# A change to a kernel

A Trainium2 kernel in raw Bass. Each change is traced through the code before it is run; then its result is given, and at the end why.

## The reference

~~~python
import numpy as np
import jax
import jax.numpy as jnp
def _softmax(x, axis=-1):
    return jax.nn.softmax(x, axis=axis)
def _gelu(x):
    return jax.nn.gelu(x, approximate=True)
def _silu(x):
    return jax.nn.silu(x)
def _sigmoid(x):
    return jax.nn.sigmoid(x)
def _layernorm(x, axis=-1, eps=1e-05):
    m = jnp.mean(x, axis=axis, keepdims=True)
    v = jnp.var(x, axis=axis, keepdims=True)
    return (x - m) / jnp.sqrt(v + eps)
def _scatter_add(tgt, idx, src, axis=0):
    return tgt.at[idx].add(src)
def _segment_sum(src, seg, n):
    return jax.ops.segment_sum(src, seg, n)
kernel_name = 'mk_xattn_seq_d1_seqx_r2_58c9fb'
def setup_inputs(seed: int=0):
    np.random.seed(seed)
    _w = jnp.asarray
    def _rec_inputs():
        import jax
        import jax.numpy as jnp
        _rk = jax.random.key(seed)
        x = -0.0003929 + 0.9999 * jax.random.normal(jax.random.fold_in(_rk, 1), (64, 512, 512), jnp.float32)
        _lenS = 512 - jax.random.randint(jax.random.fold_in(_rk, 7), (64,), 0, max(1, 512 // 4) + 1, jnp.int32)
        _lenS2 = 77 - jax.random.randint(jax.random.fold_in(_rk, 8), (64,), 0, max(1, 77 // 4) + 1, jnp.int32)
        _ctx_1024P = jax.random.normal(jax.random.fold_in(_rk, 11), (64, 16, 512), jnp.float32)
        _ctx_1024c = jax.random.dirichlet(jax.random.fold_in(_rk, 511), 0.3 * jnp.ones((16,), jnp.float32), (64, 77))
        _ctx_1024t = jnp.einsum('bsk,bkd->bsd', _ctx_1024c, _ctx_1024P)
        _ctx_1024t = _ctx_1024t * jax.lax.rsqrt(jnp.mean(jnp.square(_ctx_1024t)) + 1e-12) * 0.953939
        ctx_1024 = 2.81802e-05 + 1.00001 * (_ctx_1024t + 0.3 * jax.random.normal(jax.random.fold_in(_rk, 611), (64, 77, 512), jnp.float32))
        return (x, ctx_1024)
    x, ctx_1024 = _rec_inputs()
    def _L0_xattn_setup():
        import jax, jax.numpy as jnp
        import numpy as np
        B, SR, SF, D = (8, 1024, 1024, 512)
        key = jax.random.key(seed)
        k1, k2 = jax.random.split(key)
        H_real = jax.random.normal(k1, (B, SR, D), dtype=jnp.float32)
        H_fake = jax.random.normal(k2, (B, SF, D), dtype=jnp.float32)
        return {'H_real': H_real, 'H_fake': H_fake}
    _L0_xattn_all = _L0_xattn_setup()
    _L0_xattn_in = {k: v for k, v in _L0_xattn_all.items() if k in ()}
    del _L0_xattn_all
    return {'x': x, 'ctx_1024': ctx_1024}
def reference(x, ctx_1024):
    import jax
    import jax.numpy as jnp
    def _L0_xattn_ref(H_real, H_fake):
        import jax, jax.numpy as jnp
        import numpy as np
        B, SR, SF, D = (8, 1024, 1024, 512)
        scores = jnp.einsum('brd,bfd->brf', H_real, H_fake)
        weights = jax.nn.softmax(scores, axis=-1)
        context = jnp.einsum('brf,bfd->brd', weights, H_fake)
        return H_real + context
    x = _L0_xattn_ref(x, ctx_1024)
    return x
_drawn_inputs = setup_inputs
def setup_inputs(seed=0):
    import zlib
    import numpy as np
    out = dict(_drawn_inputs(seed))
    spreads = {}
    factors = {}
    for name, (base, spread) in spreads.items():
        noise = np.random.default_rng([zlib.crc32(name.encode()), seed]).standard_normal(out[name].shape)
        drawn = base * np.exp(spread * noise) if base else spread * noise
        out[name] = jnp.asarray(drawn.astype(out[name].dtype))
    for name, factor in factors.items():
        out[name] = (out[name] * factor).astype(out[name].dtype)
    return out
~~~

## The kernel

This version passes the check below.

~~~python
from contextlib import ExitStack
import concourse.bass as bass
from concourse import mybir
F32 = mybir.dt.float32
F32R = mybir.dt.float32r
ALU = mybir.AluOpType
ACT = mybir.ActivationFunctionType
AX = mybir.AxisListType
P = 128
UNROLL = 10
AHEAD = UNROLL - 3
DMA = 16
class Batch:
    def __init__(self, i, offset):
        assert offset >= 0
        self.index = i * UNROLL + offset
        self.slot = offset % UNROLL
        self.parity = offset % 2
        self.round = i + offset // UNROLL
        self.offset = offset
def cross_attention(nc, xT, ctxT, outT):
    B, _, C, R = xT.shape
    K = ctxT.shape[3]
    T = R // P
    assert UNROLL % 2 == 0 and 2 < AHEAD and C * R * 4 <= 4 * 2048
    PEEL = 2 + (B - 2) % UNROLL
    ROUNDS = (B - PEEL) // UNROLL
    with ExitStack() as stack:
        def sbuf(name, shape, dtype=F32):
            return stack.enter_context(nc.sbuf_tensor(name, shape, dtype))
        def psum(name, shape):
            return stack.enter_context(nc.psum_tensor(name, shape, F32))
        def semaphore(name):
            return stack.enter_context(nc.semaphore(name))
        x_sb = [sbuf(f"x_sb{s}", [P, C, R]) for s in range(UNROLL)]
        ctxT_sb = [sbuf(f"ctxT_sb{s}", [P, C, K]) for s in range(UNROLL)]
        identity = sbuf("identity", [P, P])
        neg_max = [sbuf(f"neg_max{s}", [P, T]) for s in range(2)]
        exps = [sbuf(f"exps{s}", [P, T, K]) for s in range(2)]
        row_sum = [sbuf(f"row_sum{s}", [P, T]) for s in range(2)]
        inv_sum = [sbuf(f"inv_sum{s}", [P, T]) for s in range(2)]
        probs = [sbuf(f"probs{s}", [P, T, K]) for s in range(2)]
        pT_high = [sbuf(f"pT_high{s}", [K, R], F32R) for s in range(2)]
        pT_low = [sbuf(f"pT_low{s}", [K, R], F32R) for s in range(2)]
        ctx_high = [sbuf(f"ctx_high{s}", [K, C * P], F32R) for s in range(2)]
        ctx_low = [sbuf(f"ctx_low{s}", [K, C * P], F32R) for s in range(2)]
        scores = [psum(f"scores{s}", [P, 512]) for s in range(2)]
        pT_ps = psum("pT_ps", [P, 512])
        ctx_ps = psum("ctx_ps", [P, 512])
        context = [psum(f"context{c}", [P, R]) for c in range(C)]
        x_loaded = [semaphore(f"x_loaded{s}") for s in range(UNROLL)]
        ctx_loaded = [semaphore(f"ctx_loaded{s}") for s in range(UNROLL)]
        stored = [semaphore(f"stored{s}") for s in range(UNROLL)]
        identity_zeroed = semaphore("identity_zeroed")
        identity_ready = semaphore("identity_ready")
        scores_ready = semaphore("scores_ready")
        neg_max_ready = semaphore("neg_max_ready")
        exps_ready = semaphore("exps_ready")
        inv_sum_ready = semaphore("inv_sum_ready")
        probs_ready = semaphore("probs_ready")
        pT_ready = semaphore("pT_ready")
        ctx_turned = semaphore("ctx_turned")
        pT_high_ready = semaphore("pT_high_ready")
        pT_low_ready = semaphore("pT_low_ready")
        ctx_high_ready = semaphore("ctx_high_ready")
        ctx_low_ready = semaphore("ctx_low_ready")
        context_ready = semaphore("context_ready")
        chunk_added = semaphore("chunk_added")
        def tiles(bank):
            return bank[:, 0:T * K].rearrange("p (t k) -> p t k", t=T)
        def steps(engine, step):
            for t in range(PEEL):
                step(0, t)
            with engine.Fori(0, ROUNDS) as i:
                for u in range(UNROLL):
                    step(i, PEEL + u)
            for t in range(B, B + 2):
                step(0, t)
        block = stack.enter_context(nc.Block())
        @block.sync
        def _(sp):
            def load(b):
                sp.dma_start(ctxT_sb[b.slot][:], ctxT[b.index]).then_inc(ctx_loaded[b.slot], DMA)
                sp.dma_start(x_sb[b.slot][:], xT[b.index]).then_inc(x_loaded[b.slot], DMA)
            def step(i, t):
                if t >= 2:
                    b = Batch(i, t - 2)
                    sp.wait_ge(chunk_added, b.index * C + C)
                    sp.dma_start(outT[b.index], x_sb[b.slot][:]).then_inc(stored[b.slot], DMA)
                if UNROLL <= t + AHEAD < B:
                    b = Batch(i, t + AHEAD)
                    sp.wait_ge(stored[b.slot], b.round * DMA)
                    load(b)
            for t in range(UNROLL):
                load(Batch(0, t))
            for t in range(PEEL):
                step(0, t)
            with sp.Fori(0, ROUNDS - 1) as i:
                for u in range(UNROLL):
                    step(i, PEEL + u)
            for t in range(B - UNROLL, B + 2):
                step(0, t)
            for s in range(UNROLL):
                sp.wait_ge(stored[s], len(range(s, B, UNROLL)) * DMA)
        @block.gpsimd
        def _(pool):
            nc.gpsimd.memset(identity[:], 0.0).then_inc(identity_zeroed, 1)
            pool.wait_ge(identity_zeroed, 1)
            nc.gpsimd.affine_select(out=identity[:], in_=identity[:], compare_op=ALU.not_equal, fill=1.0,
                                    base=0, pattern=[[-1, P]], channel_multiplier=1).then_inc(identity_ready, 1)
            def step(i, t):
                if t < B:
                    b = Batch(i, t)
                    pool.wait_ge(inv_sum_ready, b.index + 1)
                    if t >= 2:
                        pool.wait_ge(pT_ready, b.index - 1)
                    nc.gpsimd.tensor_tensor(probs[b.parity][:], exps[b.parity][:],
                                            inv_sum[b.parity][:].unsqueeze(2).to_broadcast([P, T, K]),
                                            ALU.mult).then_inc(probs_ready, 1)
            steps(pool, step)
        @block.tensor
        def _(pe):
            pe.wait_ge(identity_ready, 1)
            def score(b):
                pe.wait_ge(ctx_loaded[b.slot], b.round * DMA + DMA)
                pe.wait_ge(x_loaded[b.slot], b.round * DMA + DMA)
                if b.offset >= 2:
                    pe.wait_ge(exps_ready, b.index - 1)
                for t in range(T):
                    for c in range(C):
                        last = nc.tensor.matmul(tiles(scores[b.parity])[:, t, :],
                                                x_sb[b.slot][:, c, t * P:(t + 1) * P],
                                                ctxT_sb[b.slot][:, c, :], start=(c == 0), stop=(c == C - 1))
                last.then_inc(scores_ready, 1)
            def turn(b):
                if b.offset >= 1:
                    pe.wait_ge(ctx_low_ready, b.index)
                for c in range(C):
                    last = nc.tensor.transpose(ctx_ps[0:K, c * P:(c + 1) * P], ctxT_sb[b.slot][:, c, :],
                                               identity[:])
                last.then_inc(ctx_turned, 1)
                pe.wait_ge(probs_ready, b.index + 1)
                if b.offset >= 1:
                    pe.wait_ge(pT_low_ready, b.index)
                for t in range(T):
                    last = nc.tensor.transpose(pT_ps[0:K, t * P:(t + 1) * P], probs[b.parity][:, t, :],
                                               identity[:])
                last.then_inc(pT_ready, 1)
            def attend(b):
                pe.wait_ge(pT_low_ready, b.index + 1)
                pe.wait_ge(ctx_low_ready, b.index + 1)
                s = b.parity
                for c in range(C):
                    if b.offset >= 1:
                        pe.wait_ge(chunk_added, b.index * C - C + c + 1)
                    chunk = slice(c * P, (c + 1) * P)
                    nc.tensor.matmul(context[c][:], ctx_high[s][:, chunk], pT_high[s][:], start=True, stop=False)
                    nc.tensor.matmul(context[c][:], ctx_high[s][:, chunk], pT_low[s][:], start=False, stop=False)
                    nc.tensor.matmul(context[c][:], ctx_low[s][:, chunk], pT_high[s][:], start=False,
                                     stop=True).then_inc(context_ready, 1)
            def step(i, t):
                if t < B:
                    score(Batch(i, t))
                if 1 <= t < B + 1:
                    turn(Batch(i, t - 1))
                if t >= 2:
                    attend(Batch(i, t - 2))
            steps(pe, step)
        @block.scalar
        def _(act):
            def step(i, t):
                if 1 <= t < B + 1:
                    b = Batch(i, t - 1)
                    s = b.parity
                    act.wait_ge(ctx_turned, b.index + 1)
                    if t >= 3:
                        act.wait_ge(context_ready, b.index * C - C)
                    nc.scalar.activation(ctx_high[s][:], ctx_ps[0:K, :], ACT.Copy).then_inc(ctx_high_ready, 1)
                    act.wait_ge(pT_ready, b.index + 1)
                    nc.scalar.activation(pT_high[s][:], pT_ps[0:K, :], ACT.Copy).then_inc(pT_high_ready, 1)
                if t < B:
                    b = Batch(i, t)
                    s = b.parity
                    act.wait_ge(neg_max_ready, b.index + 1)
                    if t >= 2:
                        act.wait_ge(probs_ready, b.index - 1)
                    for r in range(T):
                        last = nc.scalar.activation(exps[s][:, r, :], tiles(scores[s])[:, r, :], ACT.Exp,
                                                    bias=neg_max[s][:, r:r + 1],
                                                    accum_out=row_sum[s][:, r:r + 1])
                    last.then_inc(exps_ready, 1)
            steps(act, step)
        @block.vector
        def _(dve):
            def add(b, c):
                dve.wait_ge(context_ready, b.index * C + c + 1)
                x = x_sb[b.slot][:, c, :]
                nc.vector.tensor_tensor(x, context[c][:], x, ALU.add).then_inc(chunk_added, 1)
            def low(b, bank, high, low_part, high_ready, done):
                dve.wait_ge(high_ready, b.index + 1)
                nc.vector.tensor_tensor(low_part[b.parity][:], bank[0:K, :], high[b.parity][:].bitcast(F32),
                                        ALU.subtract).then_inc(done, 1)
            def step(i, t):
                if t < B:
                    b = Batch(i, t)
                    dve.wait_ge(scores_ready, b.index + 1)
                    if t >= 2:
                        dve.wait_ge(exps_ready, b.index - 1)
                    nc.vector.tensor_reduce(neg_max[b.parity][:], tiles(scores[b.parity]), AX.X, ALU.max,
                                            negate=True).then_inc(neg_max_ready, 1)
                if 1 <= t < B + 1:
                    b = Batch(i, t - 1)
                    if t >= 3:
                        dve.wait_ge(context_ready, b.index * C - C)
                    low(b, ctx_ps, ctx_high, ctx_low, ctx_high_ready, ctx_low_ready)
                    low(b, pT_ps, pT_high, pT_low, pT_high_ready, pT_low_ready)
                if t >= 2:
                    for c in range(C):
                        add(Batch(i, t - 2), c)
                if t < B:
                    b = Batch(i, t)
                    dve.wait_ge(exps_ready, b.index + 1)
                    if t >= 2:
                        dve.wait_ge(probs_ready, b.index - 1)
                    nc.vector.reciprocal(inv_sum[b.parity][:], row_sum[b.parity][:]).then_inc(inv_sum_ready, 1)
            steps(dve, step)
def kernel(x, ctx_1024):
    import numpy as np
    import concourse.bacc as bacc
    from concourse.bass_utils import run_bass_kernel_spmd
    B, R, D = x.shape
    K = ctx_1024.shape[1]
    C = D // P
    xT = np.ascontiguousarray(np.asarray(x).reshape(B, R, C, P).transpose(0, 3, 2, 1))
    ctxT = np.ascontiguousarray(np.asarray(ctx_1024).reshape(B, K, C, P).transpose(0, 3, 2, 1))
    nc = bacc.Bacc("TRN2", target_bir_lowering=False, num_devices=1)
    xT_dram = nc.dram_tensor("xT", xT.shape, F32, kind="ExternalInput").ap()
    ctxT_dram = nc.dram_tensor("ctxT", ctxT.shape, F32, kind="ExternalInput").ap()
    outT_dram = nc.dram_tensor("outT", xT.shape, F32, kind="ExternalOutput").ap()
    cross_attention(nc, xT_dram, ctxT_dram, outT_dram)
    result = run_bass_kernel_spmd(nc, [{"xT": xT, "ctxT": ctxT}], core_ids=[0])
    outT = result.results[0]["outT"]
    return np.ascontiguousarray(outT.transpose(0, 3, 2, 1)).reshape(B, R, D)
~~~

## The check

Each version is built for the chip and then run in the instruction-level simulator with its race detector on. The run must end, and the outputs must be finite and agree with the reference within bounds. A version can fail by a data race, a semaphore race, a deadlock, NaN or inf, wrong values, a read of memory that it has not written, or a refusal by the build. The simulator fills memory that was never written with NaN and refuses most reads of bytes that still belong to an earlier tile. The race detector takes semaphore waits and drains, with what follows from them, as order. Queue order serves between TensorE's matmuls and transposes, except in the row-tile case below; on another engine it does not order a compute instruction's write after an earlier compute instruction's read, whatever the distance. It also counts as data races, when nothing orders them, two engines on one PSUM bank and 32-partition quadrant, reads included; two matmuls from different row tiles of one tiling mode into one bank and quadrant; and two Pool instructions in which different Q7 cores both read or both write the same 16 partitions, the cores being counted from each operand's start partition. A wait on an engine's compute instruction covers its earlier compute instructions. Most reads of SBUF or PSUM bytes last written under another tensor's name are refused, padding included.

## Change 1, to the kernel above

~~~diff
--- before.py
+++ after.py
@@ -8,6 +8,7 @@
 AX = mybir.AxisListType
 P = 128
 UNROLL = 10
+Q = 32
 AHEAD = UNROLL - 3
 DMA = 16
 class Batch:
@@ -22,6 +23,8 @@
     B, _, C, R = xT.shape
     K = ctxT.shape[3]
     T = R // P
+    Z = K - 2 * Q
+    assert 0 < Z and 2 * Z <= Q and R == C * P
     assert UNROLL % 2 == 0 and 2 < AHEAD and C * R * 4 <= 4 * 2048
     PEEL = 2 + (B - 2) % UNROLL
     ROUNDS = (B - PEEL) // UNROLL
@@ -39,11 +42,10 @@
         exps = [sbuf(f"exps{s}", [P, T, K]) for s in range(2)]
         row_sum = [sbuf(f"row_sum{s}", [P, T]) for s in range(2)]
         inv_sum = [sbuf(f"inv_sum{s}", [P, T]) for s in range(2)]
-        probs = [sbuf(f"probs{s}", [P, T, K]) for s in range(2)]
-        pT_high = [sbuf(f"pT_high{s}", [K, R], F32R) for s in range(2)]
-        pT_low = [sbuf(f"pT_low{s}", [K, R], F32R) for s in range(2)]
-        ctx_high = [sbuf(f"ctx_high{s}", [K, C * P], F32R) for s in range(2)]
-        ctx_low = [sbuf(f"ctx_low{s}", [K, C * P], F32R) for s in range(2)]
+        probs = [sbuf(f"probs{s}", [P, T, P]) for s in range(2)]
+        ctx_cols = [sbuf(f"ctx_cols{s}", [P, C, P]) for s in range(2)]
+        pT = [[sbuf(f"pT{s}_{n}", [P, R], F32R) for n in range(2)] for s in range(2)]
+        ctx = [[sbuf(f"ctx{s}_{n}", [P, C * P], F32R) for n in range(2)] for s in range(2)]
         scores = [psum(f"scores{s}", [P, 512]) for s in range(2)]
         pT_ps = psum("pT_ps", [P, 512])
         ctx_ps = psum("ctx_ps", [P, 512])
@@ -53,28 +55,33 @@
         stored = [semaphore(f"stored{s}") for s in range(UNROLL)]
         identity_zeroed = semaphore("identity_zeroed")
         identity_ready = semaphore("identity_ready")
+        pads_zeroed = semaphore("pads_zeroed")
         scores_ready = semaphore("scores_ready")
         neg_max_ready = semaphore("neg_max_ready")
         exps_ready = semaphore("exps_ready")
         inv_sum_ready = semaphore("inv_sum_ready")
         probs_ready = semaphore("probs_ready")
-        pT_ready = semaphore("pT_ready")
+        ctx_cols_ready = semaphore("ctx_cols_ready")
+        probs_turned = semaphore("probs_turned")
         ctx_turned = semaphore("ctx_turned")
-        pT_high_ready = semaphore("pT_high_ready")
-        pT_low_ready = semaphore("pT_low_ready")
         ctx_high_ready = semaphore("ctx_high_ready")
         ctx_low_ready = semaphore("ctx_low_ready")
+        probs_high_ready = semaphore("probs_high_ready")
+        probs_low0_ready = semaphore("probs_low0_ready")
+        probs_low_ready = semaphore("probs_low_ready")
+        probs_stacked = semaphore("probs_stacked")
         context_ready = semaphore("context_ready")
         chunk_added = semaphore("chunk_added")
         def tiles(bank):
             return bank[:, 0:T * K].rearrange("p (t k) -> p t k", t=T)
-        def steps(engine, step):
+        def steps(engine, step, looks_ahead=False):
+            rounds = ROUNDS - 1 if looks_ahead else ROUNDS
             for t in range(PEEL):
                 step(0, t)
-            with engine.Fori(0, ROUNDS) as i:
+            with engine.Fori(0, rounds) as i:
                 for u in range(UNROLL):
                     step(i, PEEL + u)
-            for t in range(B, B + 2):
+            for t in range(PEEL + rounds * UNROLL, B + 2):
                 step(0, t)
         block = stack.enter_context(nc.Block())
         @block.sync
@@ -93,13 +100,7 @@
                     load(b)
             for t in range(UNROLL):
                 load(Batch(0, t))
-            for t in range(PEEL):
-                step(0, t)
-            with sp.Fori(0, ROUNDS - 1) as i:
-                for u in range(UNROLL):
-                    step(i, PEEL + u)
-            for t in range(B - UNROLL, B + 2):
-                step(0, t)
+            steps(sp, step, looks_ahead=True)
             for s in range(UNROLL):
                 sp.wait_ge(stored[s], len(range(s, B, UNROLL)) * DMA)
         @block.gpsimd
@@ -108,19 +109,40 @@
             pool.wait_ge(identity_zeroed, 1)
             nc.gpsimd.affine_select(out=identity[:], in_=identity[:], compare_op=ALU.not_equal, fill=1.0,
                                     base=0, pattern=[[-1, P]], channel_multiplier=1).then_inc(identity_ready, 1)
-            def step(i, t):
-                if t < B:
-                    b = Batch(i, t)
+            def arrange_ctx(b):
+                cols, source = ctx_cols[b.parity], ctxT_sb[b.slot]
+                nc.gpsimd.tensor_copy(cols[:, :, 0:K], source[:])
+                nc.gpsimd.tensor_copy(cols[:, :, K:K + Z], source[:, :, 2 * Q:K])
+                nc.gpsimd.tensor_copy(cols[:, :, 3 * Q:P], source[:, :, 0:Q]).then_inc(ctx_cols_ready, 1)
+            def normalise(b):
+                scale = inv_sum[b.parity][:].unsqueeze(2)
+                for cols, keys in ((slice(0, K), slice(0, K)), (slice(K, K + Z), slice(2 * Q, K)),
+                                   (slice(3 * Q, P), slice(0, Q))):
+                    source = exps[b.parity][:, :, keys]
+                    last = nc.gpsimd.tensor_tensor(probs[b.parity][:, :, cols], source,
+                                                   scale.to_broadcast(list(source.shape)), ALU.mult)
+                last.then_inc(probs_ready, 1)
+            def step(i, t):
+                if t + 1 < B:
+                    b = Batch(i, t + 1)
+                    pool.wait_ge(ctx_loaded[b.slot], b.round * DMA + DMA)
+                    if t >= 1:
+                        pool.wait_ge(ctx_turned, b.index - 1)
+                if t < B:
+                    b = Batch(i, t)
+                    if t >= 2:
+                        pool.wait_ge(probs_turned, b.index - 1)
                     pool.wait_ge(inv_sum_ready, b.index + 1)
-                    if t >= 2:
-                        pool.wait_ge(pT_ready, b.index - 1)
-                    nc.gpsimd.tensor_tensor(probs[b.parity][:], exps[b.parity][:],
-                                            inv_sum[b.parity][:].unsqueeze(2).to_broadcast([P, T, K]),
-                                            ALU.mult).then_inc(probs_ready, 1)
-            steps(pool, step)
+                    normalise(b)
+                if t + 1 < B:
+                    arrange_ctx(Batch(i, t + 1))
+            pool.wait_ge(ctx_loaded[0], DMA)
+            arrange_ctx(Batch(0, 0))
+            steps(pool, step, looks_ahead=True)
         @block.tensor
         def _(pe):
             pe.wait_ge(identity_ready, 1)
+            pe.wait_ge(pads_zeroed, 6)
             def score(b):
                 pe.wait_ge(ctx_loaded[b.slot], b.round * DMA + DMA)
                 pe.wait_ge(x_loaded[b.slot], b.round * DMA + DMA)
@@ -133,31 +155,30 @@
                                                 ctxT_sb[b.slot][:, c, :], start=(c == 0), stop=(c == C - 1))
                 last.then_inc(scores_ready, 1)
             def turn(b):
+                pe.wait_ge(ctx_cols_ready, b.index + 1)
                 if b.offset >= 1:
                     pe.wait_ge(ctx_low_ready, b.index)
                 for c in range(C):
-                    last = nc.tensor.transpose(ctx_ps[0:K, c * P:(c + 1) * P], ctxT_sb[b.slot][:, c, :],
+                    last = nc.tensor.transpose(ctx_ps[:, c * P:(c + 1) * P], ctx_cols[b.parity][:, c, :],
                                                identity[:])
                 last.then_inc(ctx_turned, 1)
                 pe.wait_ge(probs_ready, b.index + 1)
                 if b.offset >= 1:
-                    pe.wait_ge(pT_low_ready, b.index)
+                    pe.wait_ge(probs_stacked, b.index)
                 for t in range(T):
-                    last = nc.tensor.transpose(pT_ps[0:K, t * P:(t + 1) * P], probs[b.parity][:, t, :],
+                    last = nc.tensor.transpose(pT_ps[:, t * P:(t + 1) * P], probs[b.parity][:, t, :],
                                                identity[:])
-                last.then_inc(pT_ready, 1)
+                last.then_inc(probs_turned, 1)
             def attend(b):
-                pe.wait_ge(pT_low_ready, b.index + 1)
                 pe.wait_ge(ctx_low_ready, b.index + 1)
-                s = b.parity
+                pe.wait_ge(probs_stacked, b.index + 1)
                 for c in range(C):
                     if b.offset >= 1:
                         pe.wait_ge(chunk_added, b.index * C - C + c + 1)
-                    chunk = slice(c * P, (c + 1) * P)
-                    nc.tensor.matmul(context[c][:], ctx_high[s][:, chunk], pT_high[s][:], start=True, stop=False)
-                    nc.tensor.matmul(context[c][:], ctx_high[s][:, chunk], pT_low[s][:], start=False, stop=False)
-                    nc.tensor.matmul(context[c][:], ctx_low[s][:, chunk], pT_high[s][:], start=False,
-                                     stop=True).then_inc(context_ready, 1)
+                    for n in range(2):
+                        last = nc.tensor.matmul(context[c][:], ctx[b.parity][n][:, c * P:(c + 1) * P],
+                                                pT[b.parity][n][:], start=(n == 0), stop=(n == 1))
+                    last.then_inc(context_ready, 1)
             def step(i, t):
                 if t < B:
                     score(Batch(i, t))
@@ -168,16 +189,23 @@
             steps(pe, step)
         @block.scalar
         def _(act):
-            def step(i, t):
-                if 1 <= t < B + 1:
-                    b = Batch(i, t - 1)
-                    s = b.parity
-                    act.wait_ge(ctx_turned, b.index + 1)
-                    if t >= 3:
-                        act.wait_ge(context_ready, b.index * C - C)
-                    nc.scalar.activation(ctx_high[s][:], ctx_ps[0:K, :], ACT.Copy).then_inc(ctx_high_ready, 1)
-                    act.wait_ge(pT_ready, b.index + 1)
-                    nc.scalar.activation(pT_high[s][:], pT_ps[0:K, :], ACT.Copy).then_inc(pT_high_ready, 1)
+            def copy(out, in_):
+                return nc.scalar.activation(out, in_, ACT.Copy)
+            def split_high(b, t):
+                stack0, stack1 = ctx[b.parity]
+                act.wait_ge(ctx_turned, b.index + 1)
+                if t >= 3:
+                    act.wait_ge(context_ready, b.index * C - C)
+                copy(stack0[:], ctx_ps[:])
+                copy(stack1[3 * Q:P, :], ctx_ps[Q:2 * Q, :]).then_inc(ctx_high_ready, 1)
+                act.wait_ge(probs_turned, b.index + 1)
+                copy(pT[b.parity][1][:], pT_ps[:]).then_inc(probs_high_ready, 1)
+            def complete(b):
+                act.wait_ge(probs_low_ready, b.index + 1)
+                copy(pT[b.parity][0][0:K, :], pT_ps[0:K, :]).then_inc(probs_stacked, 1)
+            def step(i, t):
+                if 1 <= t < B + 1:
+                    split_high(Batch(i, t - 1), t)
                 if t < B:
                     b = Batch(i, t)
                     s = b.parity
@@ -189,17 +217,20 @@
                                                     bias=neg_max[s][:, r:r + 1],
                                                     accum_out=row_sum[s][:, r:r + 1])
                     last.then_inc(exps_ready, 1)
+                if 1 <= t < B + 1:
+                    complete(Batch(i, t - 1))
             steps(act, step)
         @block.vector
         def _(dve):
+            for s in range(2):
+                for tile in (probs[s][:, :, K + Z:3 * Q], ctx_cols[s][:, :, K + Z:3 * Q], ctx[s][1][2 * Q:3 * Q, :].bitcast(F32)):
+                    nc.vector.memset(tile, 0.0).then_inc(pads_zeroed, 1)
             def add(b, c):
                 dve.wait_ge(context_ready, b.index * C + c + 1)
                 x = x_sb[b.slot][:, c, :]
                 nc.vector.tensor_tensor(x, context[c][:], x, ALU.add).then_inc(chunk_added, 1)
-            def low(b, bank, high, low_part, high_ready, done):
-                dve.wait_ge(high_ready, b.index + 1)
-                nc.vector.tensor_tensor(low_part[b.parity][:], bank[0:K, :], high[b.parity][:].bitcast(F32),
-                                        ALU.subtract).then_inc(done, 1)
+            def low(out, value, high):
+                return nc.vector.tensor_tensor(out, value, high.bitcast(F32), ALU.subtract)
             def step(i, t):
                 if t < B:
                     b = Batch(i, t)
@@ -210,19 +241,32 @@
                                             negate=True).then_inc(neg_max_ready, 1)
                 if 1 <= t < B + 1:
                     b = Batch(i, t - 1)
+                    stack0, stack1 = ctx[b.parity]
                     if t >= 3:
                         dve.wait_ge(context_ready, b.index * C - C)
-                    low(b, ctx_ps, ctx_high, ctx_low, ctx_high_ready, ctx_low_ready)
-                    low(b, pT_ps, pT_high, pT_low, pT_high_ready, pT_low_ready)
-                if t >= 2:
-                    for c in range(C):
-                        add(Batch(i, t - 2), c)
+                    dve.wait_ge(ctx_high_ready, b.index + 1)
+                    low(stack1[0:K, :], ctx_ps[0:K, :], stack0[0:K, :]).then_inc(ctx_low_ready, 1)
+                if t >= 2:
+                    add(Batch(i, t - 2), 0)
+                if 1 <= t < B + 1:
+                    b = Batch(i, t - 1)
+                    stack0, stack1 = pT[b.parity]
+                    dve.wait_ge(probs_high_ready, b.index + 1)
+                    low(stack0[2 * Q:P, :], pT_ps[2 * Q:P, :], stack1[2 * Q:P, :]).then_inc(probs_low0_ready, 1)
+                if t >= 2:
+                    add(Batch(i, t - 2), 1)
+                if 1 <= t < B + 1:
+                    dve.wait_ge(probs_low0_ready, b.index + 1)
+                    low(stack1[3 * Q:P, :], pT_ps[Q:2 * Q, :], stack1[Q:2 * Q, :]).then_inc(probs_low_ready, 1)
                 if t < B:
                     b = Batch(i, t)
                     dve.wait_ge(exps_ready, b.index + 1)
                     if t >= 2:
                         dve.wait_ge(probs_ready, b.index - 1)
                     nc.vector.reciprocal(inv_sum[b.parity][:], row_sum[b.parity][:]).then_inc(inv_sum_ready, 1)
+                if t >= 2:
+                    for c in range(2, C):
+                        add(Batch(i, t - 2), c)
             steps(dve, step)
 def kernel(x, ctx_1024):
     import numpy as np
~~~

### Trace

1. The hunks in order, with B=64, R=512, C=4, K=77, T=4.
 - Constants: `Q = 32`, `Z = K - 2 * Q` = 13. The assert asks 0<13, 26<=32, 512==512.
 - Buffers: `probs` widens to [128,4,128]; `ctx_cols` is new, two of [128,4,128]; `pT[s][n]` and `ctx[s][n]` are 128-row F32R tiles replacing four high/low pairs.
 - Semaphores: `pads_zeroed`, `ctx_cols_ready`, `probs_turned`, `probs_high_ready`, `probs_low0_ready`, `probs_low_ready`, `probs_stacked` come in; the `pT_*` ones go.
 - `steps` gains `looks_ahead`; SP and Pool use it.
 - Pool: `arrange_ctx` and a three-part `normalise`.
 - PE: transposes of 128 columns; two matmuls per chunk instead of three.
 - ACT: `split_high` before the exps, `complete` after them.
 - DVE: six memsets, three `low` calls interleaved with the adds.

2. Loop bounds. PEEL = 2 + 62%10 = 4, ROUNDS = 6. With `looks_ahead`, rounds = 5: t = 0..3 peeled, 4..53 looped, then `range(54, 66)`. The old SP tail was `range(B - UNROLL, B + 2)`, also 54..65. Without it, the tail is 64..65 as before. Pool at trip i=4, t=13 means batch 53, looking ahead to 54; at absolute 62 it arranges 63; at 63 `t + 1 < B` is false. SP's furthest load inside the loop is 53+7=60, under 64. The counts agree.

3. Do the two matmuls compute the right sum? Column layout of `probs` and `ctx_cols`: 0..76 keys 0..76; 77..89 keys 64..76; 90..95 zero; 96..127 keys 0..31. After the transposes those are rows.
 - `ctx[s][0]`: high parts of all those rows.
 - `ctx[s][1]`: rows 0..76 low; 77..95 zero from the memset of 64..95; 96..127 high of keys 32..63, from `ctx_ps[Q:2 * Q, :]`.
 - `pT[s][0]`: rows 64..127 first get low; `complete` then puts high in 0..76. Left: 77..89 low of 64..76, 90..95 zero, 96..127 low of 0..31.
 - `pT[s][1]`: high everywhere, then 96..127 become low of keys 32..63.
 Product n=0 gives high·high for all keys, plus ctx-high·p-low for keys 64..76 and 0..31. Product n=1 gives ctx-low·p-high for all keys, zero on 77..95, and ctx-high·p-low for 32..63. Together these are exactly the old three products, each key once.

4. Is anything read unwritten? PE waits `pads_zeroed, 6`; DVE issues 2×3 memsets, each incrementing by one. `probs` columns 77+13=90 up to 96 come from the memset, and Pool writes 0:77, 77:90, 96:128, leaving no hole. `low` on `stack0[2 * Q:P, :]` reads `stack1[64:128]`, written whole by `copy(pT[b.parity][1][:], pT_ps[:])`. `complete` fills rows 0..76 of `pT[s][0]`, so rows 0..127 are all written before `attend`. Nothing is stale.

5. The ctx memset covers rows 64..95, and `low(stack1[0:K, :], ...)` writes 0..76. Could the two writes on DVE be unordered, overlapping on 64..76? The low waits `ctx_high_ready`, which ACT raises after `ctx_turned`, which PE raises after `pads_zeroed, 6`. The semaphore chain orders them for the first batch of each parity.

6. DVE order inside the pT pair: the second `low` writes `stack1[96:128]`, which the first reads as input. Queue order would not suffice here, as the Trainium skill's VectorE page allows no reliance on same-engine order without a semaphore. `dve.wait_ge(probs_low0_ready, b.index + 1)` stands between, so the read is finished first. Its other input, `stack1[32:64]`, came from ACT under `probs_high_ready`. `complete` overwrites `stack0` rows 64..76, which the first `low` wrote; ACT waits `probs_low_ready`, raised by the later DVE instruction, which covers the earlier one.

7. Reuse two batches later. ACT at t waits `context_ready >= (t-2)*C` for batch t-1: attends through t-3 are complete, the same parity. At t=3 that is 4, batch 0. DVE's writes carry the same wait. PE's attend itself waited on `probs_stacked` and `ctx_low_ready`, so the older ACT and DVE accesses are included.

8. PSUM banks. Can ACT and DVE meet in `ctx_ps`? The low waits on `ctx_high_ready`, attached to the second ACT copy, so both reads are done. PE's next transposes wait `ctx_low_ready, b.index`. In `pT_ps` the order is PE, ACT copy, DVE, DVE, ACT `complete`, then PE on `probs_stacked, b.index`: strictly serial. The bank total is still 2+1+1+4=8, one 2 KiB tile each. `scores` and `context` keep their waits.

9. Pool's buffers. `probs` for batch t waits `probs_turned, t-1`, so batch t-2 is transposed. `ctx_cols` for t+1 waits `ctx_turned, t`, so batch t-1 is done; at t=0 parity 1 is fresh. The three Pool writes are disjoint in columns and all start at partition 0, so no two cores share 16 partitions. `exps` and `inv_sum` are freed by `probs_ready` on the last of the three, which covers the first two. Is the Pool read of `ctxT_sb` finished before the reload? Load waits `stored`, which follows `chunk_added`, then attend, then turn, which waited `ctx_cols_ready`. That also orders the Pool wait on `ctx_loaded` before the slot's next increments.

10. Deadlock, steady step t.
 - PE: score(t); turn(t-1) needs `ctx_cols_ready` t (Pool step t-2), `probs_ready` t (Pool step t-1), `probs_stacked` t-1 (ACT step t-1); attend(t-2) needs the adds of t-3, all issued by the end of DVE step t-1.
 - ACT: split_high(t-1) needs the turn; exps(t) need the reduce, first in DVE's step; complete(t-1) needs both pT lows.
 - DVE: reduce, ctx low, add 0, low, add 1, low, reciprocal, adds 2 and 3. Add 0 and 1 need attend(t-2), which needs nothing from DVE step t except `scores` progress already made. The reciprocal needs exps(t), which ACT issues before `complete`.
 - Pool: `ctx_turned` t comes before PE's probs wait, and normalise(t) needs the reciprocal of step t.
 At t=1: turn(0) needs `probs_ready` 1, given by Pool step 0, which waits only on the reciprocal of 0. At t=64 ACT and DVE still handle batch 63 and at 65 only the last adds remain. No cycle appears.

11. Operand legality. The start partitions are 0, 32, 64 and 96, with counts 77 or 128 from 0, 32 from 32, 64 from 64, 32 from 96. Each `low` has one PSUM input and one SBUF input, within the one-PSUM-input limit of the Trainium skill's PSUM page, and there are no two SBUF inputs in different quadrants. Pool touches SBUF only. Matmuls are 128×128 by 128×512 into one bank. SBUF is near 120 KiB of 208. The one open point is `ctx[s][1][2 * Q:3 * Q, :].bitcast(F32)`: zeros written as F32 and read by an F32R matmul. Zero is exact in either format; the Trainium skill does not say whether the build objects to the producer's dtype.

12. No ordering, coverage or arithmetic fault was found. The riskiest new access is the second pT `low`, overwriting rows the first one reads; `dve.wait_ge(probs_low0_ready, b.index + 1)` closes it. What doubt is left sits on the F32 memset under an F32R tile. The forecast is a pass.

Verdict before the run: it passes the check (chance of passing: 86 in 100).

### Result

The version passed the check.

## Why change 1 passed

A near version failed with a data race:

~~~text
RaceCondition: Serialization hazard (Pool instruction with Q7 core 4 writing SBUF partitions 64-79 then Pool instruction with Q7 core 0 writing SBUF partitions 64-79): the earlier instruction is Pool instruction #9 and engine Pool is only synchronized with Pool instructions through #5 when the current instruction issues; two Q7 cores both reading, or both writing, the same 16 SBUF partitions at the same time can corrupt data and hang the Pool engine (seen on trn2 hardware). Make the Pool engine wait for the earlier instruction's completion before it issues the current one.
Earlier instruction:
[cut]
~~~

From that version to this one (the hunks that bear on the fault; 8 others are left out):

~~~diff
--- before.py
+++ after.py
@@ -116,7 +110,4 @@
             nc.gpsimd.affine_select(out=identity[:], in_=identity[:], compare_op=ALU.not_equal, fill=1.0,
                                     base=0, pattern=[[-1, P]], channel_multiplier=1).then_inc(identity_ready, 1)
-            for s in range(2):
-                for tile in (probs[s][:, :, K + Z:3 * Q], ctx_cols[s][:, :, K + Z:3 * Q], ctx[s][1][2 * Q:3 * Q, :].bitcast(F32)):
-                    nc.gpsimd.memset(tile, 0.0).then_inc(pads_zeroed, 1)
             def arrange_ctx(b):
                 cols, source = ctx_cols[b.parity], ctxT_sb[b.slot]
@@ -148,8 +139,9 @@
             pool.wait_ge(ctx_loaded[0], DMA)
             arrange_ctx(Batch(0, 0))
-            steps(pool, step)
+            steps(pool, step, looks_ahead=True)
         @block.tensor
         def _(pe):
             pe.wait_ge(identity_ready, 1)
+            pe.wait_ge(pads_zeroed, 6)
             def score(b):
                 pe.wait_ge(ctx_loaded[b.slot], b.round * DMA + DMA)
@@ -237,4 +223,7 @@
         @block.vector
         def _(dve):
+            for s in range(2):
+                for tile in (probs[s][:, :, K + Z:3 * Q], ctx_cols[s][:, :, K + Z:3 * Q], ctx[s][1][2 * Q:3 * Q, :].bitcast(F32)):
+                    nc.vector.memset(tile, 0.0).then_inc(pads_zeroed, 1)
             def add(b, c):
                 dve.wait_ge(context_ready, b.index * C + c + 1)
~~~

The place most easily broken is zeroing rows 64 to 95 of `ctx[s][1]`, the only pad whose operand starts at partition 64.

The near version put that memset on Pool with `nc.gpsimd.memset(tile, 0.0)`. The deciding rule comes from the check and the message: Q7 cores are counted from each operand's start partition, and two cores may not both write the same 16 partitions unordered. In a memset of `probs` or `ctx_cols`, which start at 0, core 4 writes partitions 64-79; in the `ctx` memset core 0 writes them. The buffers differ, but the rule goes by partitions. Pool had waited only through #5, so #9 was still open. The message does not name the tiles: the later instruction is a `ctx` memset, the only Pool writes not starting at 0, and #9 is likely the `ctx_cols` memset just before it.

This version issues all six with `nc.vector.memset(tile, 0.0).then_inc(pads_zeroed, 1)`, and every remaining Pool operand starts at partition 0. `pe.wait_ge(pads_zeroed, 6)` puts the zeros before any transpose. Through `ctx_turned` and `ctx_high_ready`, it also orders the DVE memset before the DVE `low` that rewrites rows 64 to 76.

On a chip. No chip run of this version is shown, and a pass in the simulator leaves that open.

The trace in hindsight. The forecast was right. Step 9 decided it: the Pool writes "all start at partition 0", so each core keeps its own partitions. Step 5 closed the overlap that the DVE memset brings.

Step 6 is false in its reason: "the Trainium skill's VectorE page allows no reliance on same-engine order without a semaphore". That page measures stale read-after-write; the case is a write after a read, and the rule against queue order there is the check's. The wait on `probs_low0_ready` still closes it.

Step 10 is false that Pool step 0 "waits only on the reciprocal of 0": the wait on `ctx_loaded` for batch 1 stands before it. It does no harm, since SP issues that load without a wait. Step 11's counts leave out the 32 rows from 64 of the `ctx` memset, and its "128×128 by 128×512" holds for `attend` only, since `score` moves 77 columns.

Recounted, the bounds, key rows, eight banks and 121,888 bytes of SBUF hold. The pass settles step 11's doubt about the F32 memset under an F32R tile, for this build and simulator only.

To carry over. When Pool instructions are added to zero parts of several tiles, compare the operands' start partitions: two unordered writes that start at 0 and at 64, the first spanning 128 partitions, put different Q7 cores on the same partitions even though the tiles are separate.
